# A change to a kernel

A Trainium2 kernel in raw Bass. Each change is traced through the code before it is run; then its result is given, and at the end why.

## The inputs

From the reference program:

~~~python
kernel_name = 'mk_xattn_ffn_d1_seqx_r4_061e3f'
~~~

The reference program's inputs, by name, type and shape:

~~~text
x: float32 [16, 100, 512]
ctx_2048: float32 [16, 361, 512]
itok_BxS_0_1023: int32 [16, 100]
L0_xattn_W_kvc: float32 [512, 128]
L0_xattn_W_dq: float32 [512, 192]
L0_xattn_W_uq: float32 [192, 2048]
L0_xattn_W_qr: float32 [192, 1024]
L0_xattn_W_uk: float32 [128, 2048]
L0_xattn_W_kr: float32 [128, 64]
L0_xattn_W_uv: float32 [128, 2048]
L0_xattn_W_o: float32 [2048, 512]
L0_ffn_gate_w: float32 [1408, 512]
L0_ffn_up_w: float32 [1408, 512]
L0_ffn_down_w: float32 [512, 1408]
L0_ffn_gate_s: float32 [1408]
L0_ffn_up_s: float32 [1408]
L0_ffn_down_s: float32 [512]
~~~

## The kernel

This version passes the check below. Parts that the changes do not touch are left out, as marked.

~~~python
from contextlib import ExitStack
import numpy as np
import concourse.bass as bass
from concourse import mybir
F32 = mybir.dt.float32
F32R = mybir.dt.float32r
I32 = mybir.dt.int32
BF16 = mybir.dt.bfloat16
ALU = mybir.AluOpType
ACT = mybir.ActivationFunctionType
AX = mybir.AxisListType
P = 128
NB, LQ, LK, D = 16, 100, 361, 512
H, HD, R = 16, 128, 64
KVC, QC = 128, 192
LOOKBACK = 8
WIN = LOOKBACK + 1
NEG = -1e30
# ... lines 19 to 21 left out
KC = D // P
TOK = NB * LQ
GQ = 14
GR = GQ * WIN
GROUPS = 3
GSTART = (0, 13, 26)
STEP = 40
STEPS = 8
TB = STEP * STEPS
BLOCKS = TOK // TB
BG = STEPS * GROUPS
ALLG = BLOCKS * BG
PERIOD = 5
HH = H // 2
SR = GQ * HH
LT = 80
NLT = TB // LT
ROW = KVC + R
KT = 3
TROWS = KT * P
# ... lines 42 to 53 left out
def build(nc, a):
    with ExitStack() as whole:
        def sb(name, shape, dt=F32, stack=whole):
            return stack.enter_context(nc.sbuf_tensor(name, shape, dt))
        def sem(name):
            return whole.enter_context(nc.semaphore(name))
        table = nc.dram_tensor("kv_table", [NB * TROWS, ROW], F32, kind="Internal").ap()
        x1 = nc.dram_tensor("x1_rows", [TOK, D], F32, kind="Internal").ap()
        ps = whole.enter_context(nc.psum_tensor("ps", [P, 8, 512], F32))
        ident = sb("ident", [P, P])
        rows = sb("rows", [LT, NLT, D])
        with ExitStack() as plain:
            rowsT32 = sb("rowsT32", [P, KC, TB], F32, plain)
            four32 = sb("four32", [P, KC, TB], F32, plain)
        rowsT = sb("rowsT", [P, KC, TB], F32R)
        four = sb("four", [P, KC, TB], F32R)
        ln_q = NormStage("lnq", sb, sem, rows, rowsT32, None, ps, ident)
        ln_f = NormStage("lnf", sb, sem, rows, rowsT, four, ps, ident)
        sums = [sb(f"residual{i}", [LT, D]) for i in range(2)]
        scale = sb("ffn_scale", [P, 2 * IC + KC])
# ... lines 74 to 80 stand in the diff
            for name, shape, dt in (("h_hi", [P, IC, TB], F32R), ("h_lo", [P, IC, TB], F32R),
                                    ("silu", [P, 2, TB], F32), ("hidden", [P, 2, TB], F32),
                                    ("yT", [P, KC, TB], F32), ("hi_back", [P, IC - FRONT, WR], F32R)):
                ffn[name] = sb(name, shape, dt, places)
                width += shape[1] * shape[2]
            sb("ffn_gap", [P, 2 * H * D - width], F32, places)
            with ExitStack() as plain:
                ffn["raw"] = sb("ffn_raw", [P, IC, WR], F32, plain)
            ffn["lo"] = sb("ffn_lo", [P, IC, WR], F32R, places)
# ... lines 90 to 92 left out
        for name, shape, dt in (
            ("wvo_hi", [P, H, D], F32R), ("wvo_lo", [P, H, D], F32R),
            ("wl_hi", [P, H, P], F32R), ("wl_lo", [P, H, P], F32R), ("wl_2", [P, H, P], F32R),
            ("wr_hi", [P, H, R], F32R), ("wr_lo", [P, H, R], F32R), ("wr_2", [P, H, R], F32R),
            ("wdq", [P, KC, 2 * P], F32),
            ("mask", [SR, GR], F32), ("other", [P, SR], BF16), ("blocks", [P, GROUPS * GR], BF16),
            ("cosq", [GR, PERIOD * GROUPS, R // 2], F32),
            ("sinq", [GR, PERIOD * GROUPS, R], F32), ("idx_all", [GR, ALLG], I32),
# ... lines 101 to 120 stand in the diff
        def sem(name):
            return ctx.enter_context(nc.semaphore(name))
        RAWS = 4
        UQ, UK, UV, QR, WO = 0, 2 * P, 3 * P, 4 * P, 5 * P
        HW = WO + D
# ... lines 126 to 132 stand in the diff
            base = sb("row_base", [GR, ALLG], F32, index)
            joff = sb("joff", [GR, 1], F32, index)
            segf = sb("segf", [GR, ALLG], F32, index)
            key = sb("key", [GR, ALLG], F32, index)
            empty = sb("empty", [GR, ALLG], F32, index)
# ... lines 138 to 150 stand in the diff
        cosk = sb("cosk", [P, KT, R // 2])
        sink = sb("sink", [P, KT, R])
        wkv_raw = four[:, :, 0:ROW]
        wkvcT = four[:, :, ROW:ROW + P]
# ... lines 155 to 162 stand in the diff
        pad, sums, mean, ctx_hi, ctx_lo = (sem(s) for s in ("pad", "sums", "mean", "ctx_hi", "ctx_lo"))
        mm, part_ev, tab_sum, rope_c, rope_s, tab_done = (
            sem(s) for s in ("mm", "part_ev", "tab_sum", "rope_c", "rope_s", "tab_done"))
        tab_out = [sem(f"tab_out{i}") for i in range(2)]
# ... lines 167 to 177 stand in the diff
            @block.sync
            def _(sp):
                def load_ctx(n, i):
                    sp.dma_start(raw[i][:, :, 0:LK], a["ctxT"][bass.ds(n, 1), :, :, :].rearrange("o p c k -> (o p) c k")
                                 ).then_inc(ctx_in[i], 16)
                def load_head(n, i):
                    sp.dma_start(hw[i][:, :], a["head_w"][bass.ds(n, 1), :, :].rearrange("o p c -> (o p) c")
# ... lines 185 to 201 stand in the diff
                        n = 4 * q + i + 2
                        sp.wait_ge(v_mm, n - 1)
                        sp.wait_ge(r_lo, 2 * n - 2)
                        load_head(n, i % 2)
                        sp.wait_ge(mm, n - 1)
                        load_ctx(n + 2, i)
                for n in (H - 2, H - 1):
# ... lines 209 to 229 stand in the diff
                                           cosk[:, :, :], ALU.mult).then_inc(rope_c, 1)
                        pool.tensor_tensor(rs[:, :, 32 * hf:32 * hf + 32],
                                           t[:, :, KVC + 32 - 32 * hf:KVC + 64 - 32 * hf],
                                           sink[:, :, 32 * hf:32 * hf + 32], ALU.mult).then_inc(rope_s, 1)
                    pool.wait_ge(rope_c, 2 * n + 2)
                    pool.wait_ge(rope_s, 2 * n + 2)
                    pool.tensor_tensor(t[:, :, KVC:ROW], rc[:, :, :], rs[:, :, :], ALU.add).then_inc(tab_done, 1)
# ... lines 237 to 258 stand in the diff
                        act.wait_ge(mm, n - 1)
                    for c in range(KC):
                        act.activation(hi[i % 2][:, c, 0:LK], raw[i][:, c, 0:LK], ACT.Copy,
                                       accum_out=ksum[i % 2][:, c:c + 1]).then_inc(sums, 1)
                    act.wait_ge(sums, KC * (n + 1))
                    act.activation(raw[i][:, :, LK:LK + 1], ksum[i % 2][:, :].rearrange("p (c o) -> p c o", o=1),
                                   ACT.Copy, scale=1.0 / LK).then_inc(mean, 1)
# ... lines 266 to 328 stand in the diff
                def low_weights(n, q, i):
                    dve.wait_ge(part_ev, n + 1)
                    if not isinstance(n, int) or n >= 2:
                        dve.wait_ge(tab_out[i % 2], 16 * (2 * q + i // 2))
                    b = 3 * (i % 2)
                    dve.tensor_tensor(tab[i % 2][:, :, :], ps[:, b:b + 3, 0:ROW], part[i % 2][:, :, :],
                                      ALU.add).then_inc(tab_sum, 1)
# ... lines 336 to 368 stand in the diff
                for c in range(KC):
                    last = pe.matmul(ps[:, 7, c * R:(c + 1) * R], wkvcT[:, c, :], wkr[:, :],
# ... lines 371 to 379 stand in the diff
                    def high(t, c):
                        return pe.matmul(ps[:, b + t, 0:2 * ROW], hi[i % 2][:, c, t * P:(t + 1) * P],
                                         wkv[:, c, :], start=(c == 0), stop=(c == KC - 1),
                                         skip_group_check=True)
# ... lines 384 to 389 stand in the diff
                            pe.matmul(ps[:, b + t, 0:ROW], lo[i][:, c, t * P:(t + 1) * P],
                                      wkv[:, c, 0:ROW], start=False, stop=False, skip_group_check=True)
                        last = high(t, KC - 1)
                    last.then_inc(mm, 1)
                    hd = hw[i % 2]
                    pe.wait_ge(hw_in[i % 2], 16 * (2 * q + i // 2 + 1))
                    if later or n >= 1:
# ... lines 397 to 412 stand in the diff
        self.st = sb(f"{tag}_st", [LT, NLT, 6])
        self.mv = sb(f"{tag}_mv", [LT, NLT, 2])
        self.var = sb(f"{tag}_var", [LT, NLT])
        self.rstd = sb(f"{tag}_rstd", [LT, NLT])
        self.power = sb(f"{tag}_power", [LT, NLT])
        self.stats_ok, self.power_ok, self.aggr_ok, self.var_ok, self.rstd_ok, self.norm_ok, self.turned, \
            self.hi_ok, self.lo_ok = (
                sem(f"{tag}_{s}") for s in ("stats", "power", "aggr", "var", "rstd", "norm", "turned", "hi", "lo"))
        self.read = self.hi_ok if t_lo is None else self.lo_ok
        self.c4, self.c1 = Count(NLT), Count(1)
    def stats(self, dve, b, t):
        dve.bn_stats(self.st[:, t, :], self.rows[:, t, :]).then_inc(self.stats_ok, 1)
    def variance(self, dve, b):
        dve.wait_ge(self.stats_ok, self.c4(b, NLT))
# ... lines 427 to 429 left out
        dve.wait_ge(self.aggr_ok, self.c4(b, NLT))
        dve.tensor_scalar(self.var[:, :], self.mv[:, :, 1], EPS, None, ALU.add).then_inc(self.var_ok, 1)
    def root(self, pool, b):
        pool.wait_ge(self.power_ok, self.c1(b, 1))
        pool.wait_ge(self.var_ok, self.c1(b, 1))
        pool.tensor_tensor(self.rstd[:, :], self.var[:, :], self.power[:, :], ALU.pow).then_inc(self.rstd_ok, 1)
    def normalise(self, dve, b, t):
        dve.wait_ge(self.rstd_ok, self.c1(b, 1))
        dve.tensor_scalar(self.rows[:, t, :], self.rows[:, t, :], self.mv[:, t, 0:1],
                          self.rstd[:, t:t + 1], ALU.subtract, ALU.mult).then_inc(self.norm_ok, 1)
    def turn(self, pe, b, t, banks):
        pe.wait_ge(self.norm_ok, self.c4(b, t + 1))
        if t >= 2:
            pe.wait_ge(self.read, self.c4(b, t - 1))
        for c in range(KC):
            last = pe.transpose(self.ps[:, banks[t % 2], c * LT:(c + 1) * LT],
                                self.rows[:, t, c * P:(c + 1) * P], self.ident[0:LT, 0:LT])
        last.then_inc(self.turned, 1)
    def _bank(self, t, banks):
        return self.ps[:, banks[t % 2], 0:KC * LT].rearrange("p (c t) -> p c t", c=KC)
    def high(self, act, b, t, banks):
        act.wait_ge(self.turned, self.c4(b, t + 1))
        act.activation(self.t_hi[:, :, t * LT:(t + 1) * LT], self._bank(t, banks), ACT.Copy).then_inc(self.hi_ok, 1)
    def low(self, dve, b, t, banks):
        dve.wait_ge(self.hi_ok, self.c4(b, t + 1))
# ... lines 455 to 457 left out
    def piece(self, dve, b, n, x_in, loads=1):
# ... lines 459 to 474 left out
class Residual:
    def __init__(self, tag, sem, rows, src, dst):
        self.src, self.dst, self.rows = src, dst, rows
        self.loaded = [sem(f"{tag}_in{i}") for i in range(2)]
        self.summed = sem(f"{tag}_sum")
        self.stored = [sem(f"{tag}_out{i}") for i in range(2)]
    def _tile(self, ap, b, t):
        return ap[bass.ds(b * TB + t * LT, LT), :]
    def load(self, sp, b, t, fresh=False):
# ... lines 484 to 486 left out
        sp.dma_start(self.rows[i][:, :], self._tile(self.src, b, t)).then_inc(self.loaded[i], 16)
    def store(self, sp, b, t):
        sp.wait_ge(self.summed, Count(NLT)(b, t + 1))
        sp.dma_start(self._tile(self.dst, b, t), self.rows[t % 2][:, :]).then_inc(self.stored[t % 2], 16)
    def start(self, sp, b, fresh=False):
# ... lines 492 to 499 left out
                self.load(sp, b, t + 3)
    def add(self, dve, b, t, done, bank):
        i = t % 2
        dve.wait_ge(self.loaded[i], b * 32 + 16 * (t // 2) + 16)
        dve.wait_ge(done, Count(NLT)(b, t + 1))
        dve.tensor_tensor(self.rows[i][:, :], bank, self.rows[i][:, :], ALU.add).then_inc(self.summed, 1)
# ... lines 506 to 512 stand in the diff
        return ctx.enter_context(nc.semaphore(name))
    E = 2 * GROUPS
    qc_hi, qc_lo, q2_hi, q2_lo = (four[:, i, :] for i in range(4))
    kvg = sb("gathered", [GR, SLOTS, GROUPS, ROW])
    ktn = [sb(f"key_latT{i}", [P, GROUPS * GR]) for i in range(2)]
    ktr = [sb(f"key_ropeT{i}", [P, 2, GROUPS * GR]) for i in range(2)]
# ... lines 519 to 531 left out
    ctx.enter_context(nc.sbuf_tensor("shared_space", [P, 2 * E * GR + 4 * GROUPS * SR + 16], F32))
# ... lines 533 to 538 left out
    ex = [sb(f"score_exp{i}", [SR, E, WIN]) for i in range(2)]
    tot = sb("exp_sum", [SR, E])
    inv = sb("exp_inv", [SR, E])
    pn = sb("prob", [SR, E, WIN])
    zeros = sem("zeros")
    res = Residual("res", sem, sums, a["x"], x1)
# ... lines 545 to 552 stand in the diff
        sem(s) for s in ("t_mm", "t_ev", "s_mm", "s_red", "s_scl", "s_max", "s_sub", "s_exp",
                         "s_sum", "s_inv", "s_pn", "pf_ok"))
    p_mm, p_ev, av_mm, lat_ev = (sem(s) for s in ("p_mm", "p_ev", "av_mm", "lat_ev"))
    oh_ok, ol_ok, o_mm, oT_act, oT_dve, bt_mm = (
        sem(s) for s in ("oh_ok", "ol_ok", "o_mm", "oT_act", "oT_dve", "bt_mm"))
    c1, c2, c4, c8, c16, c12, c24 = (Count(n) for n in (1, 2, NLT, STEPS, 16, 12, 24))
# ... lines 559 to 582 left out
    def split_high(act, c):
        act.wait_ge(ffn_in[c], 16)
        act.activation(ffn_high(ffn, c), ffn["raw"][:, c, :], ACT.Copy).then_inc(whi_ok, 1)
    def split_low(dve, c):
        dve.wait_ge(whi_ok, c + 1)
        dve.tensor_tensor(ffn["lo"][:, c, :], ffn["raw"][:, c, :], ffn_high(ffn, c).bitcast(F32),
                          ALU.subtract).then_inc(wlo_ok, 1)
    @block.sync
    def _(sp):
        def body(b, first, last):
            sp.wait_ge(ln.turned, c4(b, NLT))
            if not last:
                sp.dma_start(rows[:, :, :], a["x"][bass.ds((b + 1) * TB, TB), :]
                             .rearrange("(t p) d -> p t d", p=LT)).then_inc(x_in, 16)
# ... lines 597 to 647 left out
            pool.tensor_copy(idx[:, :], w["idx_all"][:, bass.ds(b * BG, BG)]).then_inc(idx_ok, 1)
# ... lines 649 to 665 left out
    def _(pe):
# ... lines 667 to 709 left out
        def turn_probs(b, s):
# ... lines 711 to 713 left out
            for g in range(GROUPS):
                for e in range(2):
                    at = (g % 2) * 2 * SR + e * SR
# ... lines 717 to 719 left out
        def values(b, s):
# ... lines 721 to 723 left out
            for g in range(GROUPS):
                at = (g % 2) * 2 * SR
# ... lines 726 to 728 left out
        def body(b, first, last_block):
            pe.wait_ge(qc_lo_ok, c2(b, 2))
# ... lines 731 to 734 left out
            for o in range(4, len(q_out)):
                if o >= 20 and not first:
                    pe.wait_ge(res.summed, c4(b - 1, o - 19))
                if o == 22:
                    pe.wait_ge(q_act, c12(b, 10))
                    pe.wait_ge(q_dve, c12(b, 10))
                    turn_keys(b, 0)
                query(b, o)
            pe.wait_ge(q_act, c12(b, 11))
            pe.wait_ge(q_dve, c12(b, 11))
            turn_keys(b, 1)
            pe.wait_ge(q_act, c12(b, 12))
            pe.wait_ge(q_dve, c12(b, 12))
# ... lines 748 to 750 left out
            for s in range(STEPS):
# ... lines 752 to 757 left out
                if s + 4 < STEPS:
                    turn_keys(b, s + 4)
                for t in tiles_at(s):
                    if last_block:
                        ln_f.turn(pe, 0, t, (2, 3))
                    else:
# ... lines 764 to 773 stand in the diff
                    cols = slice(m * P, (m + 1) * P)
                    parts = (("wvo_hi", o_hi), ("wvo_hi", o_lo), ("wvo_lo", o_hi))
                    for n, (wt, xs) in enumerate(parts):
                        last = pe.matmul(ps[:, 4 + m, 0:TB], w[wt][:, h, cols], xs[h % 2][:, :],
                                         start=(h == 0 and n == 0), stop=(h == H - 1 and n == 2))
                last.then_inc(o_mm, 1)
        blocks_of(pe, body)
    @block.scalar
    def _(act):
        def split_compressed(b):
            for m, dst in enumerate((qc_hi, q2_hi)):
                act.wait_ge(qc_mm, c2(b, m + 1))
                act.activation(dst[:, :], ps[:, m, 0:TB], ACT.Copy).then_inc(qc_hi_ok, 1)
        def take_keys(b, s):
# ... lines 788 to 792 left out
            act.activation(ktr[s % 2][R:P, 1, :], ps[0:R, key_bank(s) + 1, 0:GROUPS * GR], ACT.Copy).then_inc(t_ev, 1)
# ... lines 794 to 796 left out
        def take_probs(b, s):
            act.wait_ge(p_mm, c8(b, s + 1))
            act.activation(pt[s % 2][:, 0:4 * SR], ps[0:GR, 4, 0:4 * SR], ACT.Copy).then_inc(p_ev, 1)
            act.activation(pt[s % 2][:, 4 * SR:6 * SR], ps[0:GR, 5, 0:2 * SR], ACT.Copy).then_inc(p_ev, 1)
        def take_values(b, s):
            act.wait_ge(av_mm, c8(b, s + 1))
            for g in range(GROUPS):
                q0 = s * STEP + GSTART[g]
                at = (g % 2) * 2 * SR
                if g:
                    act.wait_ge(lat_ev, c24(b, 3 * s + g))
                act.activation(
                    q_lat[:, :, q0:q0 + GQ, :].rearrange("p e q i -> p e (q i)"),
                    ps[:, 6 + g // 2, at:at + 2 * SR].rearrange("p (e r) -> p e r", e=2),
                    ACT.Copy).then_inc(lat_ev, 1)
        def high_latent(b, h):
            if h >= 2:
# ... lines 814 to 821 stand in the diff
                act.wait_ge(q_mm, c24(b, o + 1))
                act.activation(q_dst(o), ps[:, q_bank(o), 0:TB], ACT.Copy).then_inc(q_act, 1)
            take_keys(b, 1)
            exps(b, 0)
            take_keys(b, 2)
            for s in range(STEPS):
# ... lines 828 to 848 left out
            for m in (0, 2):
                act.activation(oT[:, m, :], ps[:, 4 + m, 0:TB], ACT.Copy).then_inc(oT_act, 1)
        blocks_of(act, body)
    @block.vector
    def _(dve):
        def split_compressed(b):
            for m, (hi, lo) in enumerate(((qc_hi, qc_lo), (q2_hi, q2_lo))):
                dve.wait_ge(qc_hi_ok, c2(b, m + 1))
                dve.tensor_tensor(lo[:, :], ps[:, m, 0:TB], hi[:, :].bitcast(F32),
                                  ALU.subtract).then_inc(qc_lo_ok, 1)
        def window(b, s):
# ... lines 860 to 865 left out
            dve.scalar_tensor_tensor(
# ... lines 867 to 870 left out
                op0=ALU.mult, op1=ALU.add).then_inc(s_scl, 1)
# ... lines 872 to 874 left out
            dve.tensor_tensor(sd[s % 2][:, :, :], sa[:, :, :],
                              mx[:, :].unsqueeze(2).to_broadcast([SR, E, WIN]),
                              ALU.subtract).then_inc(s_sub, 1)
        def probs(b, s):
            dve.wait_ge(s_exp, c8(b, s + 1))
            dve.tensor_reduce(tot[:, :], ex[s % 2][:, :, :], AX.X, ALU.add).then_inc(s_sum, 1)
# ... lines 881 to 883 left out
            dve.tensor_tensor(pn[:, :, :], ex[s % 2][:, :, :],
                              inv[:, :].unsqueeze(2).to_broadcast([SR, E, WIN]),
                              ALU.mult).then_inc(s_pn, 1)
# ... lines 887 to 889 left out
            dve.tensor_tensor(
# ... lines 891 to 893 left out
                .to_broadcast([SR, E, GQ, WIN]), ALU.mult).then_inc(pf_ok, 1)
        def low_latent(b, h):
            dve.wait_ge(oh_ok, c16(b, h + 1))
            dve.tensor_tensor(o_lo[h % 2][:, :], q_lat[:, h % 2, :, h // 2], o_hi[h % 2][:, :].bitcast(F32),
                              ALU.subtract).then_inc(ol_ok, 1)
        adds, stats = (5, 7, 13, 17), (3, 9, 15, 21)
        def next_norm(b, last, piece):
            if last:
                ln_f.piece(dve, 0, piece, ffn_x_in)
# ... lines 903 to 910 stand in the diff
                if o in adds and not first:
                    add_back(dve, b - 1, adds.index(o))
                if o in stats:
                    next_norm(b, last, stats.index(o))
            window(b, 0)
            probs(b, 0)
# ... lines 917 to 935 left out
            for m in (1, 3):
                dve.tensor_copy(oT[:, m, :], ps[:, 4 + m, 0:TB]).then_inc(oT_dve, 1)
        blocks_of(dve, body)
    return res, turn_back, add_back, ffn_x_in, split_high, split_low, wlo_ok
def build_ffn(nc, block, ctx, a, ffn, ps, ident, x1, rows, rowsT, four, ln, sums, scale, attention,
              low_mass, low_any, low_flag):
    def sem(name):
        return ctx.enter_context(nc.semaphore(name))
    w_lo, h_hi, h_lo, act_g, hf, oT = (ffn[s] for s in ("lo", "h_hi", "h_lo", "silu", "hidden", "yT"))
    xT_hi, xT_lo = rowsT, four
    attn_res, attn_turn_back, attn_add_back, x_in, split_high, split_low, wlo_ok = attention
    s_in, tail_in, tail_out = sem("scale_in"), sem("tail_in"), sem("tail_out")
    mass_ok, any_step, any_mm, flag_ok = (sem(s) for s in ("mass_ok", "any_step", "any_mm", "flag_ok"))
    res = Residual("fres", sem, sums, x1, a["out"])
    g_mm, u_mm, silu_ok, hf_ok, hh_ok, hl_ok, d_mm, d_act, d_dve, y_mm = (
        sem(s) for s in ("g_mm", "u_mm", "silu_ok", "hf_ok", "hh_ok", "hl_ok", "d_mm", "d_act", "d_dve", "y_mm"))
# ... lines 952 to 1067 left out
    def _(act):
# ... lines 1069 to 1076 left out
        def high(b, c):
            act.wait_ge(hf_ok, cI(b, c + 1))
            act.activation(h_hi[:, c, :], hf[:, c % 2, :], ACT.Copy).then_inc(hh_ok, 1)
# ... lines 1080 to 1111 left out
    def _(dve):
# ... lines 1113 to 1117 left out
        def low(b, c):
# ... lines 1119 to 1170 left out
def constants():
    import numpy as np
    f = np.float32
    half = R // 2
# ... lines 1175 to 1178 left out
    first = np.array([s * STEP + g for s in range(TOK // STEP) for g in GSTART])
# ... lines 1180 to 1183 left out
    other = (query < GQ) & (query != (np.arange(SR) // HH)[None, :])
    blocks = (query < GQ) & (query == (np.arange(GR) // WIN)[None, :])
# ... lines 1186 to 1202 left out
    tok, first, arrays = constants()
# ... lines 1204 to 1233 left out
~~~

## The check

Each version is built for the chip and then run in the instruction-level simulator with its race detector on. The run must end, and the outputs must be finite and agree with the reference within bounds. A version can fail by a data race, a semaphore race, a deadlock, NaN or inf, wrong values, a read of memory that it has not written, or a refusal by the build. The simulator fills memory that was never written with NaN and refuses most reads of bytes that still belong to an earlier tile.

## Change 1, to the kernel above

~~~diff
--- before.py
+++ after.py
@@ -74,7 +74,7 @@
         low_mass = sb("low_mass", [P, IC])
         low_any = sb("low_any", [P, 1])
         low_flag = sb("low_flag", [1, 1], I32)
-        qc_mm = sem("qc_mm")
+        qc = [sem(name) for name in ("qc_mm", "qc_hi_ok", "qc_lo_ok")]
         ffn = {}
         with ExitStack() as places:
             width = 0
@@ -101,20 +101,20 @@
             ("neg_all", [SR, ALLG * WIN], F32),
         ):
             w[name] = sb(name, shape, dt)
-        build_setup(nc, a, w, ps, ident, table, rows, rowsT32, four32, ln_q, qc_mm)
+        build_setup(nc, a, w, ps, ident, table, rows, rowsT32, four32, four, ln_q, qc)
         with ExitStack() as ctx:
             with nc.Block() as block:
                 shared = build_attention(nc, block, ctx, a, w, ffn, ps, ident, table, x1, rows, rowsT32, four,
-                                         ln_q, ln_f, sums, qc_mm)
+                                         ln_q, ln_f, sums, qc)
                 build_ffn(nc, block, ctx, a, ffn, ps, ident, x1, rows, rowsT, four, ln_f, sums, scale, shared,
                           low_mass, low_any, low_flag)
-def compress(pe, b, m, w, rowsT, ps, ln, qc_mm):
+def compress(pe, b, m, bank, w, rowsT, ps, ln, qc_mm):
     pe.wait_ge(ln.hi_ok, Count(NLT)(b, NLT))
     for c in range(KC):
-        last = pe.matmul(ps[:, m, 0:TB], w["wdq"][:, c, m * P:(m + 1) * P], rowsT[:, c, :],
+        last = pe.matmul(ps[:, bank, 0:TB], w["wdq"][:, c, m * P:(m + 1) * P], rowsT[:, c, :],
                          start=(c == 0), stop=(c == KC - 1))
     last.then_inc(qc_mm, 1)
-def build_setup(nc, a, w, ps, ident, table, rows, rowsT, four, ln, qc_mm):
+def build_setup(nc, a, w, ps, ident, table, rows, rowsT, four, four_r, ln, qc):
     with ExitStack() as ctx:
         def sb(name, shape, dt=F32, stack=ctx):
             return stack.enter_context(nc.sbuf_tensor(name, shape, dt))
@@ -126,7 +126,7 @@
         with ExitStack() as plain:
             raw = [sb(f"ctx_raw{i}", [P, KC, TROWS], F32, plain) for i in range(RAWS)]
         lo = [sb(f"ctx_lo{i}", [P, KC, TROWS], F32R) for i in range(RAWS)]
-        hi = [sb("ctx_hi0", [P, KC, TROWS], F32R)]
+        hi = [sb(f"ctx_hi{i}", [P, KC, TROWS], F32R) for i in range(2)]
         ksum = [sb(f"ctx_sum{i}", [P, KC]) for i in range(2)]
         with ExitStack() as index:
             segp = sb("segp", [GR, ALLG], I32, index)
@@ -138,13 +138,12 @@
             over = sb("over", [GR, ALLG], F32, index)
             other32 = sb("other32", [P, SR], F32, index)
             blocks32 = sb("blocks32", [P, GR], F32, index)
-        hi.append(sb("ctx_hi1", [P, KC, TROWS], F32R))
+        keyh = sb("keyh", [SR, ALLG, WIN])
         part = [sb(f"tab_part{i}", [P, KT, ROW]) for i in range(2)]
         tab = [sb(f"tab{i}", [P, KT, ROW]) for i in range(2)]
         segh = sb("segh", [SR, ALLG], I32)
         seghf = sb("seghf", [SR, ALLG])
         joff9 = sb("joff9", [SR, WIN])
-        keyh = sb("keyh", [SR, ALLG, WIN])
         zero = sb("zero", [P, KC, TROWS - LK - 1])
         rc = sb("rope_cos", [P, KT, R])
         rs = sb("rope_sin", [P, KT, R])
@@ -155,8 +154,9 @@
         wkr = sb("wkr", [P, R])
         wkv = sb("wkv", [P, KC, 2 * ROW], F32R)
         hw = [sb(f"head_w{i}", [P, HW]) for i in range(2)]
-        w_in, kr_in, seg_in, rk_in, const_in, mask_in = (
-            sem(s) for s in ("w_in", "kr_in", "seg_in", "rk_in", "const_in", "mask_in"))
+        w_in, kr_in, seg_in, rk_in, const_in, mask_in, ident_in, wdq_in = (
+            sem(s) for s in ("w_in", "kr_in", "seg_in", "rk_in", "const_in", "mask_in", "ident_in", "wdq_in"))
+        qc_mm, qc_hi_ok, qc_lo_ok = qc
         ctx_in = [sem(f"ctx_in{i}") for i in range(RAWS)]
         hw_in = [sem(f"head_in{i}") for i in range(2)]
         fold, fold_ev, wkv_hi, wkv_lo = (sem(s) for s in ("fold", "fold_ev", "wkv_hi", "wkv_lo"))
@@ -167,11 +167,11 @@
         l_mm, l_hi, l_lo, v_mm, v_hi, v_lo, r_hi, r_lo = (
             sem(s) for s in ("l_mm", "l_hi", "l_lo", "v_mm", "v_hi", "v_lo", "r_hi", "r_lo"))
         chain, x_in = sem("index_chain"), sem("first_rows_in")
-        index_ok, done_mark = sem("index_ok"), sb("done_mark", [1, 1])
-        def turns(eng, turn, first=0):
-            for n in range(4):
-                turn(n, 0, n)
-            with eng.Fori(1, NB // 4) as q:
+        LN_BANK = 6
+        def turns(eng, turn):
+            for n in range(8):
+                turn(n, n // 4, n % 4)
+            with eng.Fori(2, NB // 4) as q:
                 for i in range(4):
                     turn(4 * q + i, q, i)
         with nc.Block() as block:
@@ -185,17 +185,17 @@
                                  ).then_inc(hw_in[i], 16)
                 sp.dma_start(wkvcT, a["wkvcT"].rearrange("p (c k) -> p c k", c=KC)).then_inc(kr_in, 16)
                 sp.dma_start(wkr[:, :], a["wkr"]).then_inc(kr_in, 16)
+                load_ctx(0, 0)
                 sp.dma_start(wkv_raw[:, :, 0:KVC], a["wkvc"]).then_inc(w_in, 16)
-                load_ctx(0, 0)
+                load_head(0, 0)
+                load_ctx(1, 1)
                 for dst, name in ((segp, "segp"), (segh, "segh"), (base, "row_base"), (joff, "joff"), (joff9, "joff9")):
                     sp.dma_start(dst[:, :], a[name]).then_inc(seg_in, 16)
+                sp.dma_start(rows[:, :, :], a["x"][0:TB, :].rearrange("(t p) d -> p t d", p=LT)).then_inc(x_in, 16)
+                load_head(1, 1)
+                load_ctx(2, 2)
                 sp.dma_start(other32[:, :], a["other"]).then_inc(mask_in, 16)
                 sp.dma_start(blocks32[:, :], a["blocks"]).then_inc(mask_in, 16)
-                load_ctx(1, 1)
-                load_head(0, 0)
-                sp.dma_start(rows[:, :, :], a["x"][0:TB, :].rearrange("(t p) d -> p t d", p=LT)).then_inc(x_in, 16)
-                load_ctx(2, 2)
-                load_head(1, 1)
                 load_ctx(3, 3)
                 with sp.Fori(0, NB // 4 - 1) as q:
                     for i in range(4):
@@ -209,21 +209,18 @@
                     sp.wait_ge(v_mm, n - 1)
                     sp.wait_ge(r_lo, 2 * n - 2)
                     load_head(n, n % 2)
-                sp.wait_ge(const_in, 80)
+                sp.wait_ge(const_in, 48)
             @block.gpsimd
             def _(pool):
                 pool.memset(zero[:, :, :], 0.0).then_inc(pad, 1)
                 pool.dma_start(cosk[:, :, :], a["cosk"]).then_inc(rk_in, 16)
                 pool.dma_start(sink[:, :, :], a["sink"]).then_inc(rk_in, 16)
-                pool.dma_start(ident[:, :], a["ident"]).then_inc(const_in, 16)
-                pool.dma_start(w["mask"][:, :], a["mask"]).then_inc(const_in, 16)
-                pool.dma_start(w["cosq"][:, :, :], a["cosq"]).then_inc(const_in, 16)
-                pool.dma_start(w["sinq"][:, :, :], a["sinq"]).then_inc(const_in, 16)
-                pool.dma_start(w["wdq"][:, :, :], a["wdq"]).then_inc(const_in, 16)
-                pool.wait_ge(rk_in, 32)
+                pool.dma_start(ident[:, :], a["ident"]).then_inc(ident_in, 16)
                 table_rows = table.rearrange("(b t p) c -> b p t c", t=KT, p=P)
                 def rope(n, q, i):
                     t = tab[i % 2]
+                    if isinstance(n, int) and n == 0:
+                        pool.wait_ge(rk_in, 32)
                     pool.wait_ge(tab_sum, n + 1)
                     for hf in range(2):
                         pool.tensor_tensor(rc[:, :, 32 * hf:32 * hf + 32], t[:, :, KVC + 32 * hf:KVC + 32 * hf + 32],
@@ -237,22 +234,78 @@
                     pool.wait_ge(tab_done, n + 1)
                     pool.dma_start(table_rows[bass.ds(n, 1), :, :, :].rearrange("o p t c -> (o p) t c"),
                                    t[:, :, :]).then_inc(tab_out[i % 2], 16)
+                def rope_weights(n, q, i):
+                    def at(name, rows=slice(0, P)):
+                        return w[name][rows, bass.ds(n, 1), :].rearrange("p o c -> p (o c)")
+                    low = slice(R, P)
+                    pool.wait_ge(hw_in[i % 2], 16 * (2 * q + i // 2 + 1))
+                    pool.tensor_copy(at("wr_hi"), hw[i % 2][:, QR:QR + R]).then_inc(r_hi, 1)
+                    pool.tensor_copy(at("wr_2"), hw[i % 2][:, QR + R:QR + 2 * R]).then_inc(r_hi, 1)
+                    pool.wait_ge(r_hi, 2 * n + 2)
+                    pool.tensor_tensor(at("wr_lo"), hw[i % 2][:, QR:QR + R], at("wr_hi").bitcast(F32),
+                                       ALU.subtract).then_inc(r_lo, 1)
+                    pool.tensor_tensor(at("wr_2", low), hw[i % 2][low, QR + R:QR + 2 * R],
+                                       at("wr_2", low).bitcast(F32), ALU.subtract).then_inc(r_lo, 1)
+                done = [0]
+                def link(ins):
+                    done[0] += 1
+                    ins.then_inc(chain, 1)
+                    pool.wait_ge(chain, done[0])
+                def index_work():
+                    pool.wait_ge(seg_in, 80)
+                    link(pool.tensor_copy(segf[:, :], segp[:, :]))
+                    link(pool.tensor_scalar(key[:, :], segf[:, :], joff[:, 0:1], 0.0, ALU.add, ALU.max))
+                    link(pool.tensor_scalar(key[:, :], key[:, :], float(LK - 1), None, ALU.min))
+                    link(pool.tensor_scalar(empty[:, :], segf[:, :], 0.0, None, ALU.is_lt))
+                    link(pool.tensor_scalar(over[:, :], segf[:, :], float(LK - 1 + LOOKBACK), None, ALU.is_gt))
+                    link(pool.tensor_tensor(empty[:, :], empty[:, :], over[:, :], ALU.add))
+                    link(pool.tensor_scalar(over[:, :], key[:, :], -1.0, float(LK), ALU.mult, ALU.add))
+                    link(pool.tensor_tensor(over[:, :], over[:, :], empty[:, :], ALU.mult))
+                    link(pool.tensor_tensor(key[:, :], key[:, :], over[:, :], ALU.add))
+                    link(pool.tensor_tensor(key[:, :], key[:, :], base[:, :], ALU.add))
+                    link(pool.tensor_copy(w["idx_all"][:, :], key[:, :]))
+                def mask_work():
+                    pool.wait_ge(mask_in, 32)
+                    link(pool.tensor_copy(w["other"][:, :], other32[:, :]))
+                    link(pool.tensor_copy(w["blocks"][:, :].rearrange("p (g k) -> p g k", g=GROUPS),
+                                          blocks32[:, :].unsqueeze(1).to_broadcast([P, GROUPS, GR])))
+                def key_mask_work():
+                    neg = w["neg_all"][:, :].rearrange("p (g j) -> p g j", j=WIN)
+                    link(pool.tensor_copy(seghf[:, :], segh[:, :]))
+                    link(pool.tensor_tensor(keyh[:, :, :], seghf[:, :].unsqueeze(2).to_broadcast([SR, ALLG, WIN]),
+                                            joff9[:, :].unsqueeze(1).to_broadcast([SR, ALLG, WIN]), ALU.add))
+                    link(pool.tensor_scalar(neg, keyh[:, :, :], 0.0, float(LK - 1), ALU.max, ALU.min))
+                    link(pool.tensor_tensor(neg, neg, keyh[:, :, :], ALU.subtract))
+                    link(pool.tensor_tensor(neg, neg, neg, ALU.mult))
+                    link(pool.tensor_scalar(neg, neg, 0.0, NEG, ALU.is_gt, ALU.mult))
+                def turn(n, q, i):
                     if isinstance(n, int) and n == 0:
-                        ln.root(pool, 0)
-                turns(pool, rope)
+                        index_work()
+                    rope_weights(n, q, i)
+                    if not isinstance(n, int) or n >= 1:
+                        rope(n - 1, q, i - 1)
+                    if isinstance(n, int):
+                        if n == 1:
+                            pool.dma_start(w["wdq"][:, :, :], a["wdq"]).then_inc(wdq_in, 16)
+                        if n == 2:
+                            ln.root(pool, 0)
+                            mask_work()
+                        if n == 3:
+                            pool.dma_start(w["mask"][:, :], a["mask"]).then_inc(const_in, 16)
+                            pool.dma_start(w["cosq"][:, :, :], a["cosq"]).then_inc(const_in, 16)
+                        if n == 5:
+                            pool.dma_start(w["sinq"][:, :, :], a["sinq"]).then_inc(const_in, 16)
+                        if n == 6:
+                            key_mask_work()
+                turns(pool, turn)
+                rope(NB - 1, 0, NB - 1)
                 for i in range(2):
                     pool.wait_ge(tab_out[i], 16 * (NB // 2))
             @block.scalar
             def _(act):
                 act.wait_ge(pad, 1)
-                for half in (*lo, hi[0]):
+                for half in (*lo, *hi):
                     act.activation(half[:, :, LK + 1:TROWS], zero[:, :, :], ACT.Copy)
-                act.wait_ge(fold, 1)
-                act.activation(wkv_raw[:, :, KVC:ROW], ps[:, 7, 0:KC * R].rearrange("p (c r) -> p c r", c=KC),
-                               ACT.Copy).then_inc(fold_ev, 1)
-                act.wait_ge(fold_ev, 1)
-                act.wait_ge(w_in, 16)
-                act.activation(wkv[:, :, 0:ROW], wkv_raw[:, :, :], ACT.Copy).then_inc(wkv_hi, 1)
                 def high_context(n, q, i):
                     act.wait_ge(ctx_in[i], 16 * (q + 1))
                     if not isinstance(n, int) or n >= 2:
@@ -266,63 +319,38 @@
                     act.wait_ge(mean, n + 1)
                     act.activation(hi[i % 2][:, :, LK:LK + 1], raw[i][:, :, LK:LK + 1], ACT.Copy).then_inc(ctx_hi, 1)
                 def high_weights(n, i):
-                    act.wait_ge(mm, n + 1)
+                    act.wait_ge(l_mm, n + 1)
                     b = 3 * (i % 2)
                     act.activation(part[i % 2][:, :, :], ps[:, b:b + 3, ROW:2 * ROW], ACT.Copy).then_inc(part_ev, 1)
-                    act.wait_ge(l_mm, n + 1)
                     for k, name in enumerate(("wl_hi", "wl_2")):
                         act.activation(w[name][:, bass.ds(n, 1), :].rearrange("p o c -> p (o c)"),
-                                       ps[:, 6, k * P:(k + 1) * P], ACT.Copy).then_inc(l_hi, 1)
+                                       ps[:, b + k, 2 * ROW:2 * ROW + P], ACT.Copy).then_inc(l_hi, 1)
                     act.wait_ge(v_mm, n + 1)
                     act.activation(w["wvo_hi"][:, bass.ds(n, 1), :].rearrange("p o c -> p (o c)"), ps[:, 7, :],
                                    ACT.Copy).then_inc(v_hi, 1)
-                    for k, name in enumerate(("wr_hi", "wr_2")):
-                        act.activation(w[name][:, bass.ds(n, 1), :].rearrange("p o c -> p (o c)"),
-                                       hw[i % 2][:, QR + k * R:QR + (k + 1) * R], ACT.Copy).then_inc(r_hi, 1)
+                def first_high(m):
+                    act.wait_ge(qc_mm, m + 1)
+                    act.activation(four_r[:, 2 * m, :], ps[:, LN_BANK, 0:TB], ACT.Copy).then_inc(qc_hi_ok, 1)
                 def turn(n, q, i):
-                    if isinstance(n, int) and n == 1:
-                        act.wait_ge(index_ok, 1)
-                        act.activation(hi[1][:, :, LK + 1:TROWS], zero[:, :, :], ACT.Copy)
                     high_context(n, q, i)
+                    if isinstance(n, int) and n in (4, 5):
+                        ln.high(act, 0, 2 * (n - 4), (LN_BANK, LN_BANK))
                     if not isinstance(n, int) or n >= 1:
                         high_weights(n - 1, i - 1)
+                    if isinstance(n, int) and n in (4, 5):
+                        ln.high(act, 0, 2 * (n - 4) + 1, (LN_BANK, LN_BANK))
+                    if isinstance(n, int) and n in (6, 7):
+                        first_high(n - 6)
                 turns(act, turn)
                 high_weights(NB - 1, NB - 1)
-                for t in range(NLT):
-                    ln.high(act, 0, t, (0, 1))
             @block.vector
             def _(dve):
-                done = [0]
-                def link(ins):
-                    done[0] += 1
-                    ins.then_inc(chain, 1)
-                    dve.wait_ge(chain, done[0])
-                def key_mask_work():
-                    neg = w["neg_all"][:, :].rearrange("p (g j) -> p g j", j=WIN)
-                    link(dve.tensor_copy(seghf[:, :], segh[:, :]))
-                    link(dve.tensor_tensor(keyh[:, :, :], seghf[:, :].unsqueeze(2).to_broadcast([SR, ALLG, WIN]),
-                                           joff9[:, :].unsqueeze(1).to_broadcast([SR, ALLG, WIN]), ALU.add))
-                    link(dve.tensor_scalar(neg, keyh[:, :, :], 0.0, float(LK - 1), ALU.max, ALU.min))
-                    link(dve.tensor_tensor(neg, neg, keyh[:, :, :], ALU.not_equal))
-                    link(dve.tensor_scalar(neg, neg, NEG, None, ALU.mult))
-                def index_work():
-                    dve.wait_ge(seg_in, 80)
-                    link(dve.tensor_copy(segf[:, :], segp[:, :]))
-                    link(dve.tensor_scalar(key[:, :], segf[:, :], joff[:, 0:1], 0.0, ALU.add, ALU.max))
-                    link(dve.tensor_scalar(key[:, :], key[:, :], float(LK - 1), None, ALU.min))
-                    link(dve.tensor_scalar(empty[:, :], segf[:, :], 0.0, None, ALU.is_lt))
-                    link(dve.tensor_scalar(over[:, :], segf[:, :], float(LK - 1 + LOOKBACK), None, ALU.is_gt))
-                    link(dve.tensor_tensor(empty[:, :], empty[:, :], over[:, :], ALU.add))
-                    link(dve.tensor_scalar(over[:, :], key[:, :], -1.0, float(LK), ALU.mult, ALU.add))
-                    link(dve.tensor_tensor(over[:, :], over[:, :], empty[:, :], ALU.mult))
-                    link(dve.tensor_tensor(key[:, :], key[:, :], over[:, :], ALU.add))
-                    link(dve.tensor_tensor(key[:, :], key[:, :], base[:, :], ALU.add))
-                    link(dve.tensor_copy(w["idx_all"][:, :], key[:, :]))
-                    dve.wait_ge(mask_in, 32)
-                    link(dve.tensor_copy(w["other"][:, :], other32[:, :]))
-                    link(dve.tensor_copy(w["blocks"][:, :].rearrange("p (g k) -> p g k", g=GROUPS),
-                                         blocks32[:, :].unsqueeze(1).to_broadcast([P, GROUPS, GR])))
-                    dve.memset(done_mark[:, :], 0.0).then_inc(index_ok, 1)
+                dve.wait_ge(fold, 1)
+                dve.tensor_copy(wkv_raw[:, :, KVC:ROW],
+                                ps[:, 7, 0:KC * R].rearrange("p (c r) -> p c r", c=KC)).then_inc(fold_ev, 1)
+                dve.wait_ge(fold_ev, 1)
+                dve.wait_ge(w_in, 16)
+                dve.tensor_copy(wkv[:, :, 0:ROW], wkv_raw[:, :, :]).then_inc(wkv_hi, 1)
                 dve.wait_ge(wkv_hi, 1)
                 dve.tensor_tensor(wkv[:, :, ROW:2 * ROW], wkv_raw[:, :, :], wkv[:, :, 0:ROW].bitcast(F32),
                                   ALU.subtract).then_inc(wkv_lo, 1)
@@ -336,33 +364,31 @@
                     def at(name, rows=slice(0, P)):
                         return w[name][rows, bass.ds(n, 1), :].rearrange("p o c -> p (o c)")
                     dve.wait_ge(l_hi, 2 * n + 2)
-                    dve.tensor_tensor(at("wl_lo"), ps[:, 6, 0:P], at("wl_hi").bitcast(F32),
+                    dve.tensor_tensor(at("wl_lo"), ps[:, b, 2 * ROW:2 * ROW + P], at("wl_hi").bitcast(F32),
                                       ALU.subtract).then_inc(l_lo, 1)
                     low = slice(R, P)
-                    dve.tensor_tensor(at("wl_2", low), ps[low, 6, P:2 * P], at("wl_2", low).bitcast(F32),
+                    dve.tensor_tensor(at("wl_2", low), ps[low, b + 1, 2 * ROW:2 * ROW + P], at("wl_2", low).bitcast(F32),
                                       ALU.subtract).then_inc(l_lo, 1)
                     dve.wait_ge(v_hi, n + 1)
                     dve.tensor_tensor(at("wvo_lo"), ps[:, 7, :], at("wvo_hi").bitcast(F32),
                                       ALU.subtract).then_inc(v_lo, 1)
-                    dve.wait_ge(r_hi, 2 * n + 2)
-                    dve.tensor_tensor(at("wr_lo"), hw[i % 2][:, QR:QR + R], at("wr_hi").bitcast(F32),
-                                      ALU.subtract).then_inc(r_lo, 1)
-                    dve.tensor_tensor(at("wr_2", low), hw[i % 2][low, QR + R:QR + 2 * R],
-                                      at("wr_2", low).bitcast(F32), ALU.subtract).then_inc(r_lo, 1)
+                def first_low(m):
+                    dve.wait_ge(qc_hi_ok, m + 1)
+                    dve.tensor_tensor(four_r[:, 2 * m + 1, :], ps[:, LN_BANK, 0:TB], four_r[:, 2 * m, :].bitcast(F32),
+                                      ALU.subtract).then_inc(qc_lo_ok, 1)
                 def turn(n, q, i):
                     dve.wait_ge(ctx_hi, n + 1)
                     dve.tensor_tensor(lo[i][:, :, 0:LK + 1], raw[i][:, :, 0:LK + 1], hi[i % 2][:, :, 0:LK + 1].bitcast(F32),
                                       ALU.subtract).then_inc(ctx_lo, 1)
                     if not isinstance(n, int) or n >= 1:
                         low_weights(n - 1, q, i - 1)
-                    if isinstance(n, int) and n == 0:
-                        index_work()
                     if isinstance(n, int):
-                        for piece in ((0, 1, 2, 3), (4,), (5,), (6,))[n]:
+                        for piece in {1: (0, 1, 2, 3, 4), 3: (5, 6)}.get(n, ()):
                             ln.piece(dve, 0, piece, x_in)
+                        if n in (6, 7):
+                            first_low(n - 6)
                 turns(dve, turn)
                 low_weights(NB - 1, 0, NB - 1)
-                key_mask_work()
             @block.tensor
             def _(pe):
                 pe.wait_ge(kr_in, 32)
@@ -371,9 +397,23 @@
                                      start=True, stop=True)
                 last.then_inc(fold, 1)
                 pe.wait_ge(wkv_lo, 1)
+                def turn_rows(t):
+                    if t:
+                        pe.wait_ge(ln.hi_ok, t)
+                    ln.turn(pe, 0, t, (LN_BANK, LN_BANK))
                 def turn(n, q, i):
                     later = not isinstance(n, int)
                     b = 3 * (i % 2)
+                    if not later and n == 4:
+                        pe.wait_ge(ident_in, 16)
+                    if not later and n in (4, 5):
+                        turn_rows(2 * (n - 4))
+                    if not later and n in (6, 7):
+                        if n == 6:
+                            pe.wait_ge(wdq_in, 16)
+                        else:
+                            pe.wait_ge(qc_lo_ok, 1)
+                        compress(pe, 0, n - 6, LN_BANK, w, rowsT, ps, ln, qc_mm)
                     pe.wait_ge(ctx_hi, n + 1)
                     if later or n >= 2:
                         pe.wait_ge(tab_sum, n - 1)
@@ -384,6 +424,8 @@
                     for t in range(KT):
                         for c in range(KC - 1):
                             high(t, c)
+                    if not later and n in (4, 5):
+                        turn_rows(2 * (n - 4) + 1)
                     pe.wait_ge(ctx_lo, n + 1)
                     for t in range(KT):
                         for c in range(KC):
@@ -397,16 +439,11 @@
                         pe.wait_ge(l_lo, 2 * n)
                         pe.wait_ge(v_lo, 1 * n)
                     for k in range(2):
-                        last = pe.matmul(ps[:, 6, k * P:(k + 1) * P], hd[:, UQ + k * P:UQ + (k + 1) * P],
+                        last = pe.matmul(ps[:, b + k, 2 * ROW:2 * ROW + P], hd[:, UQ + k * P:UQ + (k + 1) * P],
                                          hd[:, UK:UK + P], start=True, stop=True)
                     last.then_inc(l_mm, 1)
                     pe.matmul(ps[:, 7, :], hd[:, UV:UV + P], hd[:, WO:HW], start=True, stop=True).then_inc(v_mm, 1)
                 turns(pe, turn)
-                pe.wait_ge(tab_sum, NB - 1)
-                for t in range(NLT):
-                    ln.turn(pe, 0, t, (0, 1))
-                for m in range(2):
-                    compress(pe, 0, m, w, rowsT, ps, ln, qc_mm)
 class NormStage:
     def __init__(self, tag, sb, sem, rows, t_hi, t_lo, ps, ident):
         self.rows, self.t_hi, self.t_lo, self.ps, self.ident = rows, t_hi, t_lo, ps, ident
@@ -506,7 +543,7 @@
     def finish(self, sp):
         for s in self.stored:
             sp.wait_ge(s, 32 * BLOCKS)
-def build_attention(nc, block, ctx, a, w, ffn, ps, ident, table, x1, rows, rowsT, four, ln, ln_f, sums, qc_mm):
+def build_attention(nc, block, ctx, a, w, ffn, ps, ident, table, x1, rows, rowsT, four, ln, ln_f, sums, qc):
     def sb(name, shape, dt=F32, stack=ctx):
         return stack.enter_context(nc.sbuf_tensor(name, shape, dt))
     def sem(name):
@@ -545,8 +582,8 @@
     x_in, ffn_x_in, tick = sem("x_in"), sem("x1_in"), sem("waited_tick")
     ffn_in = [sem(f"ffn_in{c}") for c in range(IC)]
     whi_ok, wlo_ok = sem("ffn_hi_ok"), sem("ffn_lo_ok")
-    qc_hi_ok, qc_lo_ok, q_mm, q_act, q_dve = (
-        sem(s) for s in ("qc_hi_ok", "qc_lo_ok", "q_mm", "q_act", "q_dve"))
+    qc_mm, qc_hi_ok, qc_lo_ok = qc
+    q_mm, q_act, q_dve = (sem(s) for s in ("q_mm", "q_act", "q_dve"))
     idx_ok, rot_cs, rot_ok = (sem(s) for s in ("idx_ok", "rot_cos_sin", "rot_ok"))
     gath = [sem(f"gathered{i}") for i in range(SLOTS)]
     t_mm, t_ev, s_mm, s_red, s_scl, s_max, s_sub, s_exp, s_sum, s_inv, s_pn, pf_ok = (
@@ -764,10 +801,10 @@
                         ln.turn(pe, b + 1, t, (2, 3))
                 if s == STEPS - 1 and not last_block:
                     pe.wait_ge(s_red, c16(b, 16))
-                    compress(pe, b + 1, 0, w, rowsT, ps, ln, qc_mm)
+                    compress(pe, b + 1, 0, 0, w, rowsT, ps, ln, qc_mm)
                 values(b, s)
             if not last_block:
-                compress(pe, b + 1, 1, w, rowsT, ps, ln, qc_mm)
+                compress(pe, b + 1, 1, 1, w, rowsT, ps, ln, qc_mm)
             for h in range(H):
                 pe.wait_ge(ol_ok, c16(b, h + 1))
                 for m in range(KC):
@@ -814,8 +851,6 @@
                 act.wait_ge(o_mm, c16(b, h - 1))
             act.activation(o_hi[h % 2][:, :], q_lat[:, h % 2, :, h // 2], ACT.Copy).then_inc(oh_ok, 1)
         def body(b, first, last):
-            if first:
-                split_compressed(b)
             for o in range(0, len(q_out), 2):
                 if o == 22:
                     take_keys(b, 0)
@@ -903,8 +938,6 @@
             else:
                 ln.piece(dve, b + 1, piece, x_in, loads=b + 1)
         def body(b, first, last):
-            if first:
-                split_compressed(b)
             for o in range(1, len(q_out), 2):
                 dve.wait_ge(q_mm, c24(b, o + 1))
                 dve.tensor_copy(q_dst(o), ps[:, q_bank(o), 0:TB]).then_inc(q_dve, 1)
~~~

### Trace

1. Hunks in order.
- `qc_mm` becomes the list `qc` of three semaphores in the outer scope. `compress` gains `bank`, and setup gains `four_r`.
- Both `hi` buffers are now allocated before the `index` stack, and `keyh` takes the place on top of it. `done_mark` and `index_ok` go; `ident_in` and `wdq_in` come.
- `turns` unrolls 8 turns, then loops q=2..3.
- Sync: load order changes; `const_in` 80 becomes 48.
- Pool takes `rope_weights`, `index_work`, `mask_work` and `key_mask_work`.
- Scalar: the fold copy leaves, `high_weights` waits `l_mm`, and LN and first splits run inside turns.
- Vector: it takes the fold copies and loses the index and r work; `first_low` is added.
- PE: the l products move from bank 6 to banks b, b+1, columns 384:512. Transposes and compress run in bank 6 during turns 4 to 7.
- Attention: the first `split_compressed` is removed, and later compress calls name banks 0 and 1.

2. Space. TOK=1600, TB=320, BLOCKS=5, ALLG=120, SR=112, GR=126. `keyh` is 120*9*4=4320 bytes. The index set is six of 480, plus 4, 448 and 504 = 3836 bytes, so it fits under `keyh`. Before, `hi[1]` (6144) covered the index and `keyh` had its own 4320: 10464 in all. The sum is still 10464, less `done_mark`. No growth.

3. Can `keyh` overwrite live index bytes? Its writer is Pool's `key_mask_work` at n=6. Every reader of segp, base, joff, other32 and blocks32 is an earlier Pool `link`, each waited on `chain`. The DMA writers were waited with `seg_in` 80 and `mask_in` 32. Only Pool increments `chain` now, so `pool.wait_ge(chain, done[0])` orders them all.

4. Padding of `hi[1]`: Act writes it ahead of all `ctx_hi` increments, in the strict FIFO of its queue, and PE reads after `ctx_hi`. It no longer shares bytes with the index, so the removed `index_ok` wait has nothing left to guard.

5. Fold on Vector: `dve.wait_ge(fold, 1)`, copy of bank 7, `fold_ev`, `w_in`, wkv copy, `wkv_hi`, subtraction, `wkv_lo`. PE waits `wkv_lo` before turn 0 writes bank 7. The columns 128:192 written beside the DMA into 0:128 are disjoint from it.

6. Unrolled indices. Turn 4: q=1, i=0, `low_weights(3, 1, -1)`: b=3*((-1)%2)=3, tab[1], wait 16*(2-1)=16, which is the store of n=1. Correct. Turn 7: `low_weights(6, 1, 2)` waits tab_out[0] at 48, the stores 0, 2, 4. Turn 8 (symbolic, q=2, i=0): 16*(4-1)=48 for n=7, the stores 1, 3, 5. The last one uses i=15, n=15: 16*7. Good.

7. l products. 2*ROW=384, and 384+128=512 fills the bank. `start=True` there clears has_written bits of a table group already closed by `high(t, KC-1)`; data stays. Act now waits `l_mm` n+1 before reading `part`, so no PE write into bank b meets that read.

8. May turn N restart bank b while turn N-2's l columns are still read? `tab_sum` N-1 alone does not cover `wl_lo`, which follows it. But PE turn N-1 executed `pe.wait_ge(l_lo, 2 * n)` with n=N-1, i.e. 2N-2, the full count after `low_weights(N-2)`. For N=2 turn 1 waits l_lo 2. For N=15 turn 14 waits 28. Act's l reads precede `l_hi`, hence `l_lo`. Covered.

9. Readers against each other. After `part_ev`, Act goes on to read `ps[:, b + k, 2 * ROW:...]` while Vector reads `ps[:, b:b + 3, 0:ROW]`. Formerly Act's second read was in bank 6. Nothing orders these two reads in bank b. The Trainium skill's PSUM page says two engines reading one bank and quadrant at once collide on silicon, reads against reads included. So a hardware hazard is real here. Under the check, however, both are reads of disjoint columns, with no write between them; whether its detector counts that is not visible. It remains the main open risk. The later `wl_lo` reads wait `l_hi` 2n+2 and are clean.

10. `part` reuse: Act writes part[n%2] after l_mm n+1, which stands behind l_lo 2n, so the `tab_sum` of n-2 is past.

11. Head weights. Pool waits hw_in[i%2] at 16*(n//2+1). The reload of n waits v_mm n-1 and r_lo 2n-2, i.e. `rope_weights(n-2)` and the PE reads done. Pool calls `rope_weights(n)` before `rope(n-1)`, so of Pool head 3 (r_lo 4) needs only turn 1 as far as `rope_weights(1)`, ahead of its wait for tab_sum 1. No cycle.

12. LN chain. Vector runs pieces 0..4 in turn 1, Pool `root` in turn 2 after tab_sum 2, Vector 5 and 6 in turn 3. If piece 4 waited `rstd_ok`, Vector turn 1 would block Pool for ever. The body of `piece` is left out; pieces 0 to 3 as stats for four tiles, 4 as variance and 5, 6 as normalisation is consistent with seven pieces, but not shown.

13. Bank 6. PE turn 4: `ident_in`, transpose 0, then the highs, then `hi_ok` 1 and transpose 1. Act turn 4: ctx(4), LN 0, weights(3), LN 1. Weights(3) needs only turn 3 PE work. Turn 5 waits hi_ok 2, then 3. Turn 6: `compress` waits hi_ok 4 and `wdq_in`; the Act split waits qc_mm 1, Vector `qc_hi_ok` 1. Turn 7 PE waits `qc_lo_ok` 1, which Vector turn 6 gives without PE turn 7. All bank 6 handovers are waited.

14. `four_r` shares bytes with wkv_raw and wkvcT. Their last readers are Vector's subtraction (before `wkv_lo`) and PE's fold; first_high runs after `qc_mm`, behind both. Slots 0, 2 high and 1, 3 low match `qc_hi, qc_lo, q2_hi, q2_lo`. Attention's `c2(0, 2)`=2 meets the two setup increments, and block 1 starts at 2.

15. Values. The mask was (clamp != key)*NEG; now the squared difference > 0, times NEG, gives the same set with finite squares. Pool's F32R splits keep the hi/lo form. Pool touches SBUF only. `const_in`: three DMAs = 48.

16. Weighing. No write race, miscount or alias fault is found. The riskiest new write is the restart of bank b over the l columns, closed by `pe.wait_ge(l_lo, 2 * n)` one turn earlier. The open items are the Act/Vector reads sharing bank b and the unseen `piece`. The forecast is a pass, with a bank conflict report as the most likely alternative.

Verdict before the run: it passes the check (chance of passing: 66 in 100).

### Result

The version failed with a data race.

~~~text
PsumBankConflict: PSUM bank conflict (core 0): DVE READ(ps) and the earlier Activation READ(ps) both use PSUM bank 0, partitions 0-31, and nothing orders them: the earlier instruction is Activation instruction #20 and engine DVE is only synchronized with Activation instructions through #19.
Prior Instruction I-571 : ACT Activation out=[dt.float32r@wl_hi_set:[[2048, 128], [1, 128]]] in=[dt.float32@ps_set+384:[[4096, 128], [1, 128]], 0, 1, 0] func=ActivationFunctionType.Copy  update:S[l_hi]++1
Current Instruction I-854 : DVE TensorTensor wait:S[part_ev]>=1 out=[dt.float32@tab0_set:[[576, 128], [1, 576]]] in=[dt.float32@ps_set:[[4096, 128], [512, 3], [1, 192]], dt.float32@tab_part0_set:[[576, 128], [1, 576]]] op=AluOpType.add  update:S[tab_sum]++1
~~~

## Trying a fix

Step 9 found it: Activation's `wl_hi` copy reads `ps_set+384` in bank 0, while Vector's table sum, released by `part_ev` alone, reads the same bank. The sum must wait for both `l_hi` increments; moving that existing wait forward keeps the product placement.

~~~diff
--- before.py
+++ after.py
@@ -357,4 +357,5 @@
                 def low_weights(n, q, i):
                     dve.wait_ge(part_ev, n + 1)
+                    dve.wait_ge(l_hi, 2 * n + 2)
                     if not isinstance(n, int) or n >= 2:
                         dve.wait_ge(tab_out[i % 2], 16 * (2 * q + i // 2))
@@ -364,5 +365,4 @@
                     def at(name, rows=slice(0, P)):
                         return w[name][rows, bass.ds(n, 1), :].rearrange("p o c -> p (o c)")
-                    dve.wait_ge(l_hi, 2 * n + 2)
                     dve.tensor_tensor(at("wl_lo"), ps[:, b, 2 * ROW:2 * ROW + P], at("wl_hi").bitcast(F32),
                                       ALU.subtract).then_inc(l_lo, 1)
~~~

`l_hi` at 2n+2 covers both Activation copies before Vector reads bank b. Activation's next reads are in bank 7 or the other triple. Those copies need only `l_mm`, so the earlier wait adds no cycle, and no count or allocation changes. Other bank handovers appear ordered. The remaining risk is a fault hidden so far, chiefly the left-out body of `piece` or the new Pool work. Chance of passing: 82 in 100.

The patched version failed with a data race.

~~~text
RaceCondition: Serialization hazard (Pool instruction with Q7 core 4 reading SBUF partitions 64-79 then Pool instruction with Q7 core 0 reading SBUF partitions 64-79): the earlier instruction is Pool instruction #23 and engine Pool is only synchronized with Pool instructions through #22 when the current instruction issues; two Q7 cores both reading, or both writing, the same 16 SBUF partitions at the same time can corrupt data and hang the Pool engine (seen on trn2 hardware). Make the Pool engine wait for the earlier instruction's completion before it issues the current one.
Earlier instruction:
I-200 :  PL TensorTensor wait:S[r_hi]>=2 out=[dt.float32r@wr_lo_set:[[1024, 128], [1, 64]]] in=[dt.float32@head_w0_set+512:[[1152, 128], [1, 64]], dt.float32@wr_hi_set:[[1024, 128], [1, 64]]] op=AluOpType.subtract  update:S[r_lo]++1
Current instruction:
[cut]
~~~

### A second try, on top of the first

The bank conflict is gone; a fault it hid now shows. `wr_lo` starts at partition 0, so Q7 core 4 reads partitions 64-79. The next subtraction uses `low = slice(R, P)`, and Pool counts cores from the operand's start partition, so core 0 reads 64-79. The current instruction is cut, but the code puts the `wr_2` subtraction there. `r_hi` at 2n+2 covers only the two copies, hence synchronization through #22; #23 is `wr_lo`. Moving `rope_weights` to Pool set this off. The same slip lies behind `wr_2`: at turn 0 the next head's copy starts at partition 0 with no wait on that subtraction. The repair needs a completion wait on each side: `r_lo` at 2n+1 before it and 2n+2 after it. This leaves the work on Pool.

~~~diff
--- before.py
+++ after.py
@@ -245,6 +245,8 @@
                     pool.tensor_tensor(at("wr_lo"), hw[i % 2][:, QR:QR + R], at("wr_hi").bitcast(F32),
                                        ALU.subtract).then_inc(r_lo, 1)
+                    pool.wait_ge(r_lo, 2 * n + 1)
                     pool.tensor_tensor(at("wr_2", low), hw[i % 2][low, QR + R:QR + 2 * R],
                                        at("wr_2", low).bitcast(F32), ALU.subtract).then_inc(r_lo, 1)
+                    pool.wait_ge(r_lo, 2 * n + 2)
                 done = [0]
                 def link(ins):
~~~

Each head adds two to `r_lo`, so 2n+1 names completion of `wr_lo` and 2n+2 that of `wr_2`, in unrolled and looped turns alike. Both increments come from earlier Pool instructions, so no cycle arises, and Sync's totals stay the same. All other printed Pool compute operands start at partition 0. The left-out `piece` and the later handover to attention remain the chief risks of another hidden fault. Chance of passing: 80 in 100.

The patched version passed the check.

The passing run confirms both repairs together; the run of the first patch showed its race gone. The `r_lo` waits were not run alone, and the patched version was not run on a chip. The patches cure both faults and give up two overlaps: the table sum with the l copies, and the `wr_2` subtraction with its neighbours on Pool. The first cause's "must wait for both `l_hi` increments" is too strict: firing `part_ev` from a `part` copy placed after the l copies would also serve. The first forecast's "bank 7 or the other triple" omits bank 6, which `ln.high` reads in turns 4 and 5 and `first_high` in turns 6 and 7.

## Why change 1 failed

Two rules decide. The Trainium skill's PSUM page requires two engines in one bank and quadrant to be ordered, reads against reads and disjoint columns included. Before change 1 the l products sat in bank 6, so Scalar's later reads missed the banks of Vector's table sum. By that page a chip is harmed when the reads overlap in time: `PSUM_COLLISION` and mostly wrong data for the colliding readers.

The second rule is that two Q7 cores must not both read, or both write, the same 16 partitions at the same time, a hazard that is real on trn2. The cores are counted from the operand's start partition, so an instruction on `low` must be separated by completion waits from Pool neighbours that start at partition 0 and reach partition 64 or beyond. Before change 1 both r subtractions ran on Vector, where no Q7 core took part. This kernel on a chip was not run.

The trace in hindsight. Step 9 found the exact pair and stated that "Nothing orders these two reads in bank b", then left it open with "whether its detector counts that is not visible". The PSUM page cited in that same step already makes a bank conflict cover reads against reads at disjoint columns. "No write between them" is the test for a memory race and does not clear a bank conflict.

Step 16 then named the restart of bank b the riskiest new write, although step 8 had closed it, and still forecast a pass. The unordered pair appears at head 0 and should have decided the forecast. Step 7 checked only PE writes against the `part` read, and the move of the l products needed the other reader of the bank as well.

The trace missed the second fault. Step 11 counted `r_lo` only for the reload of the head weights, and step 15 cleared Pool's splits by their values and by their staying in SBUF. Neither asked which Q7 core serves `low`. The patched version has neither fault.

To carry over. When a change moves a matmul output into a PSUM bank that other data already uses, list every TensorE, Scalar and Vector access to that bank, reads included, and check that any two by different engines in one quadrant are ordered. A semaphore orders only the accesses up to the instruction that fires it. When a change moves work to Pool, compare the start partitions of neighbouring instructions' operands. Where different Q7 cores would both read, or both write, the same 16 partitions, see that a completion wait stands between the two instructions.
